# Mamba-style state-space block followed by a two-expert feed-forward block

A Trainium2 kernel in raw Bass, and a series of changes to it. Each change is traced through the code, then its result is given.

The kernel runs two blocks in raw engine streams, each over 8 passes of one batch pair (512 tokens). In mamba_block a pass normalises its input, projects it with matmuls on high and low parts, applies convolution taps on VectorE and steps through 32 attention slots. The gate, RMS norm, output projection, layer norm and residual of pass i - 1 run inside pass i (those of the last pass run behind the loop), and SP then stores o_sb into x1_dram. expert_block reads x1_dram, runs a Gelu expert and a Relu expert, keeps the one that the gate logits favour, normalises, adds the residual and writes out. Semaphores, most of them with awaited values that grow with the pass number, order the engines and DMAs.

## The inputs

The reference program's inputs, by name, type and shape:

~~~text
L0_attn_u: float32 [16, 256, 256]
L0_attn_W_in: float32 [4640, 256]
L0_attn_z_bias: float32 [256]
L0_attn_conv_w: float32 [4352, 4]
L0_attn_conv_b: float32 [4352]
L0_attn_D: float32 [32]
L0_attn_rms_w: float32 [256]
L0_attn_W_out: float32 [256, 256]
L0_ffn_Wg: float32 [2, 256]
L0_ffn_W0a: float32 [512, 256]
L0_ffn_b0a: float32 [512]
L0_ffn_W0b: float32 [256, 512]
L0_ffn_b0b: float32 [256]
L0_ffn_W1a: float32 [512, 256]
L0_ffn_b1a: float32 [512]
L0_ffn_W1b: float32 [256, 512]
L0_ffn_b1b: float32 [256]
~~~

## The kernel

This version passes the check below. Parts that the changes do not touch are left out, as marked.

~~~python
from contextlib import ExitStack
import concourse.bass as bass
import numpy as np
from concourse import mybir
F32 = mybir.dt.float32
F32R = mybir.dt.float32r
BF16 = mybir.dt.bfloat16
ALU = mybir.AluOpType
ACT = mybir.ActivationFunctionType
P = 128
BATCH, SEQ, DM = 16, 256, 256
HEADS, NSTATE, HDIM, TAPS = 32, 64, 8, 4
PAIRS = BATCH // 2
TOK = 2 * SEQ
NBC = TOK // P
KT = DM // P
XT = HEADS * HDIM // P
NT = HEADS * NSTATE // P
TILES = XT + 2 * NT
QUADS, QH, QT = 4, 8, 8
SLOTS = 2 * NT
ZA = DM + HEADS
FF = 2 * DM
FT = FF // P
EPS = 1e-5
LAG = 11
STEP = 4
GUARDS = P // STEP - 1
CSL = 3 * QH
HPT = CSL + 3 + GUARDS
def shared_jobs(first):
    jobs = ["XH0", "XH1"]
    for n in range(SLOTS):
        jobs += slot_jobs(n, first)
    return jobs
# ... lines 36 to 58 left out
JOBS = {True: shared_jobs(True), False: shared_jobs(False)}
TAIL_JOBS = ["BT30-", "BT31-", "ST3-", "YT0-", "YT1-", "OP0-", "OP1-"]
JOBS_FIRST, JOBS_EACH = len(JOBS[True]), len(JOBS[False])
# ... lines 62 to 85 left out
def mamba_block(nc, u, w_tiles, w_za, z_bias, conv_w, conv_b, d_skip, rms_w, w_out, mats, pick, marks, cs_dram, x1_dram):
    with ExitStack() as ctx:
        def sb(name, shape, dt=F32):
            return ctx.enter_context(nc.sbuf_tensor(name, shape, dt))
        def ps(name, shape=(P, 512)):
            return ctx.enter_context(nc.psum_tensor(name, list(shape), F32))
        def sem(name):
            return ctx.enter_context(nc.semaphore(name))
# ... lines 94 to 110 left out
        NL, NM = 4, 2
# ... lines 112 to 158 left out
        s_yg, s_sq, s_ms, s_rms, s_yn = sem("s_yg"), sem("s_sq"), sem("s_ms"), sem("s_rms"), sem("s_yn")
        s_ln2, s_ln2pow, s_x1, s_x1out, s_ures = sem("s_ln2"), sem("s_ln2pow"), sem("s_x1"), sem("s_x1out"), sem("s_ures")
        s_xn2, s_held = sem("s_xn2"), sem("s_held")
        u_p = u.rearrange("(i b) (c p) d -> i p (b c) d", b=2, p=P)
        x1_p = x1_dram.rearrange("i (k p) d -> i p k d", p=P)
        def of_pass(t, i):
            if isinstance(i, int):
                return t[i]
            return t[bass.ds(i, 1)].rearrange("o p k d -> (o p) k d")
# ... lines 168 to 173 left out
        def jobs_before(i):
            return i * JOBS_EACH + (JOBS_FIRST - JOBS_EACH)
# ... lines 176 to 187 left out
        def tile_of(n):
            return n % (2 * QT)
        WQ = TILES * P // 2
# ... lines 191 to 193 left out
        def _(sp_):
            w_src = w_tiles.rearrange("(k p) n -> p k n", p=P)
            sp_.dma_start(u_in[:], of_pass(u_p, 0)).then_inc(s_u, 16)
            sp_.dma_start(mats_sb[:], mats).then_inc(s_const, 16)
            sp_.dma_start(cw[:], conv_w).then_inc(s_const, 16)
            sp_.dma_start(cb[:], conv_b).then_inc(s_const, 16)
            sp_.dma_start(zb[:], z_bias.rearrange("(o n) -> o n", o=1).broadcast_to([P, DM])).then_inc(s_const, 16)
            sp_.dma_start(dsk[:], d_skip.rearrange("(o n) -> o n", o=1).broadcast_to([P, HEADS])).then_inc(s_const, 16)
            sp_.dma_start(rw[:], rms_w).then_inc(s_const, 16)
            sp_.dma_start(u_res[:, 0:2, :].rearrange("p a b -> p (a b)"),
                          w_out.rearrange("(k p) n -> p k n", p=P)).then_inc(s_wo, 16)
            sp_.dma_start(z_silu[:, 0:3, :].rearrange("p a b -> p (a b)")[:, 0:KT * ZA],
                          w_za.rearrange("(k p) n -> p k n", p=P)).then_inc(s_wo, 16)
            for c in range(4):
                if c >= 2:
                    sp_.wait_ge(s_wsplit, 2 * (c - 1))
                sp_.dma_start(stage[:, (c % 2) * WQ:(c % 2 + 1) * WQ],
                              w_src[:, c // 2, (c % 2) * WQ:(c % 2 + 1) * WQ]).then_inc(s_wld[c % 2], 16)
            def one_pass(i):
                first = isinstance(i, int)
                if not first:
                    sp_.wait_ge(s_ln, i * 13)
                    sp_.dma_start(u_in[:], of_pass(u_p, i)).then_inc(s_u, 16)
                sp_.wait_ge(s_parts, i * 3 + 3)
                sp_.sem_inc(s_held, 1)
                if not first:
                    sp_.wait_ge(s_dmov[0], i * 32)
                    sp_.wait_ge(s_dmov[1], i * 32)
                sp_.dma_start(cs_dram.rearrange("a h n -> h a n"), cs_parts[:]).then_inc(s_csst, 16)
                sp_.wait_ge(s_csst, i * 16 + 16)
                sp_.sem_inc(s_held, 1)
                if not first:
                    sp_.wait_ge(s_d, i * SLOTS)
                else:
                    sp_.wait_ge(s_pick, 48)
                for part in range(3):
                    sp_.dma_start(d_stat[part * QH:(part + 1) * QH],
                                  cs_dram[part].rearrange("(q k) n -> k q n", k=QH)).then_inc(s_dstat, 16)
                for q in range(QUADS):
                    if q == 2 and not first:
                        residual(i - 1, i)
                    if q >= 2 or not first:
                        sp_.wait_ge(s_d, i * SLOTS + QH * (q - 1))
                    sp_.dma_start(d_mov[CSL:CSL + 3, q % 2],
                                  cs_dram[:, q * QH:(q + 1) * QH, :]).then_inc(s_dmov[q % 2], 16)
                    if q == 2 and not first:
                        store(i - 1)
            def residual(i, body):
                sp_.wait_ge(s_zsilu, body + 1)
                sp_.dma_start(u_res[:], of_pass(u_p, i)).then_inc(s_ures, 16)
            def store(i):
                sp_.wait_ge(s_x1, i + 1)
                sp_.dma_start(of_pass(x1_p, i), o_sb[:]).then_inc(s_x1out, 16)
            sp_.sem_inc(s_x1out, 16)
            one_pass(0)
            with sp_.Fori(1, PAIRS) as i:
                one_pass(i)
            residual(PAIRS - 1, PAIRS - 1)
            store(PAIRS - 1)
            sp_.wait_ge(s_x1out, 16 * (PAIRS + 1))
        @block.tensor
        def _(pe):
            def split3(out, a, a2, b, b2, k, last, start=None):
                for m, (x, y) in enumerate(((a, b), (a, b2), (a2, b))):
                    r = nc.tensor.matmul(out, x, y, start=(k == 0 and m == 0), stop=(last and m == 2))
                return r
            def open_job(name, i):
                j = job(name, i)
                if not (isinstance(j, int) and j < 2):
                    pe.wait_ge(s_tdone, j - 1)
                return p_t[bank(name, i)]
            def norm_transposes(i):
                pe.wait_ge(s_ln, i * 13 + 13)
                for k in range(KT):
                    t = open_job(f"XH{k}", i)
                    for c in range(NBC):
                        r = nc.tensor.transpose(t[:, c * P:(c + 1) * P], u_norm[:, c, k * P:(k + 1) * P], ident)
                    r.then_inc(s_tfull, 1)
            def project(i, m):
                if not (isinstance(i, int) and i == 0 and m < 2):
                    pe.wait_ge(s_tap0, i * TILES + m - 1)
                if m == 0:
                    pe.wait_ge(s_tdone, job("XH1", i) + 1)
                for k in range(KT):
                    cols = slice(m * P, (m + 1) * P)
                    r = split3(p_proj[m % 2][:], w_hi[:, k, cols], w_lo[:, k, cols], xh_hi[:, k], xh_lo[:, k], k, k == KT - 1)
                r.then_inc(s_proj, 1)
            def project_za(i, c):
                t = open_job(f"ZA{c}", i)
                for k in range(KT):
                    cols = slice(c * P, (c + 1) * P)
                    r = split3(t[:, 0:ZA], xh_hi[:, k, cols], xh_lo[:, k, cols], za_hi[:, k], za_lo[:, k], k, k == KT - 1)
                r.then_inc(s_tfull, 1)
            def cumsums(i):
                t = open_job("CST", i)
                pe.wait_ge(s_sp, i + 1)
                for c in range(NBC):
                    r = nc.tensor.matmul(t[0:HEADS, c * P:(c + 1) * P], sp[:, c], upto, start=True, stop=True)
# ... lines 292 to 408 left out
            def one_pass(i):
                first = isinstance(i, int)
                norm_transposes(i)
                project(i, 0)
                project(i, 1)
                for n in range(SLOTS):
                    project(i, XT + n)
                    if n < NBC:
                        project_za(i, n)
                    if n == 6:
                        cumsums(i)
                    attend(n, i)
                    if not first:
                        if n == 15:
                            y_transposes(i - 1, i)
                        if n in (16, 17):
                            project_out(i - 1, n - 16, i)
# ... lines 426 to 466 left out
            def silu_x(i):
                v = xT[:].rearrange("p a b -> p (a b)")
                act.wait_ge(s_tap0, i * TILES + XT)
                nc.scalar.activation(v, v, ACT.Silu).then_inc(s_xsilu, 1)
# ... lines 471 to 505 left out
            def one_pass(i):
                first = isinstance(i, int)
                newest_tap(i, 0)
                newest_tap(i, 1)
                for n in range(SLOTS):
                    ahead = heads_at(n + 1, i) if n + 1 < SLOTS else (i, n + 1 - LAG)
                    if ahead:
                        decays(*ahead)
                    newest_tap(i, XT + n)
                    if n == 5:
                        softplus(i)
                    if n % QT == 1:
                        q = (n // QT - 1) % QUADS
                        if n > QT or not first:
                            silu_group(i if n > QT else i - 1, q)
                        if n == QT + 1:
                            silu_x(i)
                        if n == 2 * QT + 1:
                            silu_z(i)
                    if n == 12:
                        exp_cs(i)
                    if n == 13 and not first:
                        squares(i - 1)
# ... lines 529 to 537 left out
        def _(pool):
            pool.memset(mhalf[:], -0.5).then_inc(s_init, 1)
            pool.memset(states[:].rearrange("p a b c -> p (a b c)"), 0.0).then_inc(s_init, 1)
            pool.dma_start(d_stat[CSL:HPT], marks).then_inc(s_pick, 16)
            for half in range(2):
                pool.dma_start(d_mov[:, half], pick).then_inc(s_pick, 16)
            pool.wait_ge(s_init, 2)
            def causal(i, g):
                pool.wait_ge(s_exp, i * SLOTS + g + 1)
                pool.sem_inc(s_held, 1)
                v = decay[:, g % NL].rearrange("p (c l) -> p c l", c=NBC)
                pool.affine_select(out=v, in_=v, compare_op=ALU.is_ge, fill=0.0, base=0,
                                   pattern=[[0, NBC], [1, P]], channel_multiplier=-1).then_inc(s_mask, 1)
            def pow_of(out, src, done, ready, value, i):
                pool.wait_ge(ready, value)
                pool.tensor_tensor(out, src, mhalf[:], ALU.pow).then_inc(done, 1)
            def x_scaled(i):
                pool.wait_ge(s_tdone, job("XT1", i) + 1)
                if not isinstance(i, int):
                    pool.wait_ge(s_yev, i * 12)
                for b in range(2):
                    if b == 0:
                        pool.wait_ge(s_ecs, i + 1)
                    pool.tensor_tensor(x_dec[:, b].rearrange("p (h d) -> p h d", d=HDIM),
                                       x_tok[:, 2 * b].rearrange("p (h d) -> p h d", d=HDIM),
                                       e_cs[:, 2 * b].unsqueeze(2).broadcast_to([P, HEADS, HDIM]), ALU.mult)\
                        .then_inc(s_xdec if b else s_xskip, 1)
                for c in range(NBC):
                    pool.tensor_tensor(x_skip[:, c].rearrange("p (h d) -> p h d", d=HDIM),
                                       x_tok[:, c].rearrange("p (h d) -> p h d", d=HDIM),
                                       dsk[:].unsqueeze(2).broadcast_to([P, HEADS, HDIM]), ALU.mult)\
                        .then_inc(s_xskip, 1)
            def one_pass(i):
                first = isinstance(i, int)
                pow_of(rstd[:], ve[:], s_lnpow, s_ln, i * 13 + 9, i)
                for n in range(SLOTS):
                    ahead = heads_at(n + 1, i) if n + 1 < SLOTS else (i, n + 1 - LAG)
                    if ahead:
                        causal(*ahead)
                    if n == 12:
                        x_scaled(i)
                    if not first:
                        if n == 14:
                            pow_of(rms[:], ms[:], s_rms, s_ms, i, i)
                        if n == 18:
                            pow_of(rstd2[:], ve2[:], s_ln2pow, s_ln2, i * 9, i)
            one_pass(0)
            with pool.Fori(1, PAIRS) as i:
                one_pass(i)
            for n in range(LAG - 1):
                causal(PAIRS - 1, n + 1 - LAG + SLOTS)
            pow_of(rms[:], ms[:], s_rms, s_ms, PAIRS, PAIRS)
            pow_of(rstd2[:], ve2[:], s_ln2pow, s_ln2, PAIRS * 9, PAIRS)
        @block.vector
        def _(dve):
            def split_weights(c):
                dve.wait_ge(s_wld[c % 2], 16 * (c // 2 + 1))
                cols = slice((c % 2) * WQ, (c % 2 + 1) * WQ)
                raw = stage[:, cols]
                nc.vector.tensor_copy(w_hi[:, c // 2, cols], raw).then_inc(s_wsplit, 1)
                dve.wait_ge(s_wsplit, 2 * c + 1)
                nc.vector.tensor_tensor(w_lo[:, c // 2, cols], raw, w_hi[:, c // 2, cols].bitcast(F32),
                                        ALU.subtract).then_inc(s_wsplit, 1)
            def split_small():
                dve.wait_ge(s_const, 16 * 6)
                dve.wait_ge(s_wo, 32)
                wo = u_res[:, 0:2, :]
                for k in range(KT):
                    nc.vector.tensor_scalar(o_sb[:, k], wo[:, k], rw[:, k:k + 1], None, ALU.mult).then_inc(s_tc, 1)
                dve.wait_ge(s_tc, 2)
                nc.vector.tensor_copy(wo_hi[:].rearrange("p a b -> p (a b)"), o_sb[:, 0:2].rearrange("p a b -> p (a b)")).then_inc(s_tc, 1)
                za = z_silu[:, 0:3, :].rearrange("p a b -> p (a b)")[:, 0:KT * ZA]
                nc.vector.tensor_copy(za_hi[:].rearrange("p a b -> p (a b)"), za).then_inc(s_tc, 1)
                dve.wait_ge(s_tc, 4)
                nc.vector.tensor_tensor(wo_lo[:].rearrange("p a b -> p (a b)"), o_sb[:, 0:2].rearrange("p a b -> p (a b)"),
                                        wo_hi[:].rearrange("p a b -> p (a b)").bitcast(F32), ALU.subtract).then_inc(s_small, 1)
                nc.vector.tensor_tensor(za_lo[:].rearrange("p a b -> p (a b)"), za,
                                        za_hi[:].rearrange("p a b -> p (a b)").bitcast(F32), ALU.subtract).then_inc(s_small, 1)
            TC0 = 4
            def layernorm_in(i):
                dve.wait_ge(s_u, i * 16 + 16)
                if not isinstance(i, int):
                    dve.wait_ge(s_x1out, i * 16)
                    dve.wait_ge(s_tfull, jobs_before(i))
                for c in range(NBC):
                    nc.vector.bn_stats(stats[:, c], u_in[:, c]).then_inc(s_ln, 1)
                for c in range(NBC):
                    dve.wait_ge(s_ln, i * 13 + c + 1)
                    dve.sem_inc(s_held, 1)
                    nc.vector.bn_aggr(mv[:, c], stats[:, c]).then_inc(s_ln, 1)
                dve.wait_ge(s_ln, i * 13 + 8)
                nc.vector.tensor_scalar(ve[:], mv[:, :, 1], EPS, None, ALU.add).then_inc(s_ln, 1)
                dve.wait_ge(s_lnpow, i + 1)
                for c in range(NBC):
                    nc.vector.tensor_scalar(u_norm[:, c], u_in[:, c], mv[:, c, 0:1], rstd[:, c:c + 1],
                                            ALU.subtract, ALU.mult).then_inc(s_ln, 1)
            def take(name, i):
                dve.wait_ge(s_tfull, job(name, i) + 1)
                return p_t[bank(name, i)]
            def split_job(name, i, hi, lo, count):
                t = take(name, i)
                nc.vector.tensor_copy(hi, t[:]).then_inc(s_tc, 1)
                dve.wait_ge(s_tc, count)
                nc.vector.tensor_tensor(lo, t[:], hi.bitcast(F32), ALU.subtract).then_inc(s_tdone, 1)
            def take_norm(i):
                if not isinstance(i, int):
                    dve.wait_ge(s_proj, i * TILES)
                for k in range(KT):
                    base = i * 4 + (TC0 + k + 1 - 2) if not isinstance(i, int) else TC0 + k + 1
                    split_job(f"XH{k}", i, xh_hi[:, k], xh_lo[:, k], base)
            def take_za(i, c):
                t = take(f"ZA{c}", i)
                if not isinstance(i, int) and c == 0:
                    dve.wait_ge(s_zsilu, i)
                nc.vector.tensor_tensor(z_raw[:, c], t[:, 0:DM], zb[:], ALU.add)
                nc.vector.tensor_copy(a_log[:, c], t[:, DM:ZA]).then_inc(s_tdone, 1)
            def flat(t):
                return t[:].rearrange("p a b -> p (a b)")
            def abs_a(i):
                dve.wait_ge(s_tdone, job("ZA3", i) + 1)
                nc.vector.scalar_tensor_tensor(out=flat(a_abs), in0=flat(a_log), scalar=-1.0, in1=flat(a_log),
                                               op0=ALU.mult, op1=ALU.max).then_inc(s_abs, 1)
# ... lines 660 to 689 left out
            def take_b(i, q, h, body, tag):
                t = take(f"BT{q}{h}{tag}", body)
                nc.vector.tensor_copy(b_tok[:, h], t[:]).then_inc(s_tdone, 1)
# ... lines 693 to 695 left out
                    dve.wait_ge(s_yoff, i * QUADS + q)
                for e in range(2):
                    rows = slice(e * NSTATE, (e + 1) * NSTATE)
                    cols = slice(e * HDIM, (e + 1) * HDIM)
                    r = nc.vector.tensor_copy(states[rows, :, :, cols].rearrange("p a b c -> p (a b) c"),
                                              t[rows, 0:16 * HDIM].rearrange("p (a c) -> p a c", c=2 * HDIM)[:, :, cols])
                r.then_inc(s_tdone, 1)
            def taps(i, m, w):
                shift = TAPS - 1 - w
                dst = xT[:, m] if m < XT else bc[:, tile_of(m - XT)]
                d3 = dst.rearrange("p (b t) -> p b t", b=2)
                src = p_proj[m % 2][:].rearrange("p (b t) -> p b t", b=2)
                before, done = {2: (s_tap3, s_tap2), 1: (s_tap2, s_tap1), 0: (s_tap1, s_tap0)}[w]
                dve.wait_ge(before, i * TILES + m + 1)
                nc.vector.scalar_tensor_tensor(out=d3[:, :, shift:], in0=src[:, :, :SEQ - shift], scalar=cw[:, m, w:w + 1],
                                               in1=d3[:, :, shift:], op0=ALU.mult, op1=ALU.add).then_inc(done, 1)
            def mix(i, g):
                dve.wait_ge(s_mask, i * SLOTS + g + 1)
                dve.wait_ge(s_g, i * SLOTS + g + 1)
                if not (isinstance(i, int) and i == 0 and g < NM):
                    dve.wait_ge(s_y, i * SLOTS + g - NM + 1)
                nc.vector.tensor_tensor(mixed[:, g % NM], p_g[g % 2][:], decay[:, g % NL], ALU.mult).then_inc(s_m, 1)
            def take_y(i, q):
                dve.wait_ge(s_y, i * SLOTS + (q + 1) * QH)
                dve.wait_ge(s_yoff, i * QUADS + q + 1)
                dve.wait_ge(s_xskip, i * 5 + 5)
                cols = slice(q * QH * HDIM, (q + 1) * QH * HDIM)
                nc.vector.tensor_tensor(y_sum[:, :, cols], p_y[:, 0:256].rearrange("p (c n) -> p c n", c=NBC),
                                        x_skip[:, :, cols], ALU.add).then_inc(s_yev, 1)
                nc.vector.tensor_tensor(y_tmp[:].rearrange("p b (h d) -> p b h d", d=HDIM),
                                        p_y[:, 256:384].rearrange("p (b h d) -> p b h d", b=2, d=HDIM),
                                        e_cs[:, 1::2, q * QH:(q + 1) * QH].unsqueeze(3).broadcast_to([P, 2, QH, HDIM]),
                                        ALU.mult).then_inc(s_yev, 1)
                dve.wait_ge(s_yev, i * 12 + 3 * q + 2)
                nc.vector.tensor_tensor(y_sum[:, 1::2, cols], y_sum[:, 1::2, cols], y_tmp[:], ALU.add).then_inc(s_yev, 1)
            def gate(i):
                dve.wait_ge(s_yev, i * 12 + 12)
                dve.wait_ge(s_zsilu, i + 1)
                dve.wait_ge(s_x1out, i * 16 + 16)
                nc.vector.tensor_tensor(flat(yg), flat(y_sum), flat(z_silu), ALU.mult).then_inc(s_yg, 1)
            def mean_squares(i):
                dve.wait_ge(s_sq, i * 4 + 4)
                nc.vector.tensor_scalar(ms[:], ss[:], 1.0 / DM, EPS, ALU.mult, ALU.add).then_inc(s_ms, 1)
            def rms_norm(i):
                dve.wait_ge(s_rms, i + 1)
                for c in range(NBC):
                    nc.vector.tensor_scalar(yg[:, c], yg[:, c], rms[:, c:c + 1], None, ALU.mult).then_inc(s_yn, 1)
            def take_yT(i, body):
                for k in range(KT):
                    if isinstance(i, int):
                        count = TC0 + 4 * (PAIRS - 1) + 2 + k + 1
                    else:
                        count = body * 4 + (TC0 + k + 1)
                    split_job(f"YT{k}-", body, yT_hi[:, k], yT_lo[:, k], count)
            def take_out(i, h, body):
                t = take(f"OP{h}-", body)
                nc.vector.tensor_copy(o_sb[:, 2 * h:2 * h + 2].rearrange("p a b -> p (a b)"), t[:]).then_inc(s_tdone, 1)
            def layernorm_out(i, body):
                for c in range(NBC):
                    dve.wait_ge(s_tdone, job("OP1-", body) + 1)
                    nc.vector.bn_stats(stats2[:, c], o_sb[:, c]).then_inc(s_ln2, 1)
                for c in range(NBC):
                    dve.wait_ge(s_ln2, i * 9 + c + 1)
                    dve.sem_inc(s_held, 1)
                    nc.vector.bn_aggr(mv2[:, c], stats2[:, c]).then_inc(s_ln2, 1)
                dve.wait_ge(s_ln2, i * 9 + 8)
                nc.vector.tensor_scalar(ve2[:], mv2[:, :, 1], EPS, None, ALU.add).then_inc(s_ln2, 1)
            def residual_sum(i):
                dve.wait_ge(s_ln2pow, i + 1)
                for c in range(NBC):
                    nc.vector.tensor_scalar(o_sb[:, c], o_sb[:, c], mv2[:, c, 0:1], rstd2[:, c:c + 1],
                                            ALU.subtract, ALU.mult).then_inc(s_xn2, 1)
                dve.wait_ge(s_xn2, i * 4 + 4)
                dve.wait_ge(s_ures, i * 16 + 16)
                nc.vector.tensor_tensor(flat(o_sb), flat(o_sb), flat(u_res), ALU.add).then_inc(s_x1, 1)
            def slot_attention(n, i, tail=False):
                now = ((i - 1, n - LAG + SLOTS) if n < LAG else None) if tail else heads_at(n, i)
# ... lines 773 to 784 left out
            def one_pass(i):
                first = isinstance(i, int)
                layernorm_in(i)
                take_norm(i)
                for w in (2, 1, 0):
                    taps(i, 0, w)
                    taps(i, 1, w)
                for n in range(SLOTS):
                    taps(i, XT + n, 2)
                    if n:
                        taps(i, XT + n - 1, 0)
                    taps(i, XT + n, 1)
                    if n < NBC:
                        take_za(i, n)
                    if n == NBC:
                        abs_a(i)
                    if n == 5:
                        softplus_sum(i)
                    if n == 6:
                        take_cs(i)
                    if n == LAG:
                        take_x(i)
                    slot_attention(n, i)
                    if not first:
                        if n == 12:
                            gate(i - 1)
                        if n == 13:
                            mean_squares(i - 1)
                        if n == 14:
                            rms_norm(i - 1)
                        if n == 15:
                            take_yT(i - 1, i)
                        if n in (16, 17):
                            take_out(i - 1, n - 16, i)
                        if n == 17:
                            layernorm_out(i - 1, i)
                        if n == 19:
                            residual_sum(i - 1)
                taps(i, TILES - 1, 0)
# ... lines 824 to 836 left out
            take_out(PAIRS - 1, 1, PAIRS)
            layernorm_out(PAIRS - 1, PAIRS)
            residual_sum(PAIRS - 1)
def expert_block(nc, x1_dram, w_up, b_up, w_down, b_down, w_gate, mats, out):
    with ExitStack() as ctx:
        def sb(name, shape, dt=F32):
            return ctx.enter_context(nc.sbuf_tensor(name, shape, dt))
        def ps(name):
            return ctx.enter_context(nc.psum_tensor(name, [P, 512], F32))
        def sem(name):
            return ctx.enter_context(nc.semaphore(name))
        E = 2
        up_hi, up_lo = sb("up_hi", [P, E * KT, FF], F32R), sb("up_lo", [P, E * KT, FF], F32R)
        dn_hi, dn_lo = sb("dn_hi", [P, E * FT, DM], F32R), sb("dn_lo", [P, E * FT, DM], F32R)
        gt_hi, gt_lo = sb("gt_hi", [P, KT * E], F32R), sb("gt_lo", [P, KT * E], F32R)
        raw_up, raw_dn, raw_gt = sb("raw_up", [P, E * KT, FF]), sb("raw_dn", [P, E * FT, DM]), sb("raw_gt", [P, KT * E])
        ident = sb("f_ident", [P, P])
        bu = sb("bu", [P, E * FT])
        bd = sb("bd", [P, E, DM])
        x_in, x_norm, x_res = sb("x_in", [P, NBC, DM]), sb("x_norm", [P, NBC, DM]), sb("x_res", [P, NBC, DM])
        xh_hi, xh_lo = sb("f_xh_hi", [P, KT, TOK], F32R), sb("f_xh_lo", [P, KT, TOK], F32R)
        hid = sb("hid", [P, 2, TOK])
        h_hi, h_lo = sb("h_hi", [P, E * FT, TOK], F32R), sb("h_lo", [P, E * FT, TOK], F32R)
        y0, y1 = sb("y0", [P, NBC, DM]), sb("y1", [P, NBC, DM])
        first_wins, second_wins = sb("first_wins", [P, NBC]), sb("second_wins", [P, NBC])
        logits = sb("logits", [P, NBC, E])
        stats, mv = sb("f_stats", [P, NBC, 6]), sb("f_mv", [P, NBC, 2])
        ve, rstd = sb("f_ve", [P, NBC]), sb("f_rstd", [P, NBC])
        stats2, mv2 = sb("f_stats2", [P, NBC, 6]), sb("f_mv2", [P, NBC, 2])
        ve2, rstd2 = sb("f_ve2", [P, NBC]), sb("f_rstd2", [P, NBC])
        mhalf = sb("f_mhalf", [P, NBC])
        p_up = [ps("p_up0"), ps("p_up1")]
        p_dn = [[ps(f"p_dn{h}{e}") for e in range(E)] for h in range(2)]
        p_x, p_gt = ps("p_x"), ps("p_gt")
        f_wld, f_wsplit, f_x, f_ln, f_pow, f_init = (sem(n) for n in ("f_wld", "f_wsplit", "f_x", "f_ln", "f_pow", "f_init"))
        f_tr, f_xh, f_gl, f_gate = (sem(n) for n in ("f_tr", "f_xh", "f_gl", "f_gate"))
        f_up, f_act, f_h, f_hhi, f_dn, f_y = (sem(n) for n in ("f_up", "f_act", "f_h", "f_hhi", "f_dn", "f_y"))
        f_ln2, f_pow2, f_res, f_sum, f_out, f_comb = (sem(n) for n in ("f_ln2", "f_pow2", "f_res", "f_sum", "f_out", "f_comb"))
        f_nrm, f_held = sem("f_nrm"), sem("f_held")
        x1_p = x1_dram.rearrange("i (k p) d -> i p k d", p=P)
        out_p = out.rearrange("(i b) (c p) d -> i p (b c) d", b=2, p=P)
        def of_pass(t, i):
            if isinstance(i, int):
                return t[i]
            return t[bass.ds(i, 1)].rearrange("o p k d -> (o p) k d")
        def flat(t):
            return t[:].rearrange("p a b -> p (a b)")
        block = ctx.enter_context(nc.Block())
        def start_only(i, n=1):
            return isinstance(i, int) and i < n
        def run(eng, one_pass):
            one_pass(0)
            with eng.Fori(1, PAIRS - 1) as i:
                one_pass(i)
            one_pass(PAIRS - 1)
        def is_last(i):
            return isinstance(i, int) and i == PAIRS - 1
        @block.sync
        def _(sp_):
            sp_.dma_start(x_in[:], of_pass(x1_p, 0)).then_inc(f_x, 16)
            sp_.dma_start(raw_up[:], w_up.rearrange("e (k p) n -> p (e k) n", p=P)).then_inc(f_wld, 16)
            sp_.dma_start(raw_dn[:], w_down.rearrange("e (f p) n -> p (e f) n", p=P)).then_inc(f_wld, 16)
            sp_.dma_start(raw_gt[:], w_gate).then_inc(f_wld, 16)
            sp_.dma_start(ident[:], mats[:, 0:P]).then_inc(f_wld, 16)
            sp_.dma_start(bu[:], b_up).then_inc(f_wld, 16)
            sp_.dma_start(flat(bd), b_down.rearrange("(o n) -> o n", o=1).broadcast_to([P, E * DM])).then_inc(f_wld, 16)
            def one_pass(i):
                if not is_last(i):
                    sp_.wait_ge(f_ln, i * 13 + 13)
                    sp_.dma_start(x_in[:], of_pass(x1_p, i + 1)).then_inc(f_x, 16)
                if not start_only(i):
                    sp_.wait_ge(f_sum, i)
                sp_.dma_start(x_res[:], of_pass(x1_p, i)).then_inc(f_res, 16)
                sp_.wait_ge(f_sum, i + 1)
                sp_.dma_start(of_pass(out_p, i), y0[:]).then_inc(f_out, 16)
            run(sp_, one_pass)
            sp_.wait_ge(f_out, 16 * PAIRS)
        @block.tensor
        def _(pe):
            def split3(out_, a, a2, b, b2, first, last):
                for m, (x, y) in enumerate(((a, b), (a, b2), (a2, b))):
                    r = nc.tensor.matmul(out_, x, y, start=(first and m == 0), stop=(last and m == 2))
                return r
# ... lines 920 to 960 left out
            def one_pass(i):
                gate_logits(i)
                up(i)
                if not is_last(i):
                    transposes(i + 1)
                down(i)
# ... lines 967 to 970 left out
        @block.scalar
        def _(act):
            def one_pass(i):
                for m in range(E * FT):
                    act.wait_ge(f_up, i * (E * FT) + m + 1)
                    if not (start_only(i) and m < 2):
                        act.wait_ge(f_h, i * (E * FT) + m - 1)
                    nc.scalar.activation(hid[:, m % 2], p_up[m % 2][:], ACT.Gelu if m < FT else ACT.Relu,
                                         bias=bu[:, m:m + 1]).then_inc(f_act, 1)
            act.wait_ge(f_wld, 16 * 6)
            run(act, one_pass)
        @block.gpsimd
        def _(pool):
            def norm_pow(i):
                pool.wait_ge(f_ln, i * 13 + 9)
                pool.tensor_tensor(rstd[:], ve[:], mhalf[:], ALU.pow).then_inc(f_pow, 1)
            def one_pass(i):
                if not is_last(i):
                    norm_pow(i + 1)
                pool.wait_ge(f_ln2, i * 9 + 9)
                pool.tensor_tensor(rstd2[:], ve2[:], mhalf[:], ALU.pow).then_inc(f_pow2, 1)
            pool.memset(mhalf[:], -0.5).then_inc(f_init, 1)
            pool.wait_ge(f_init, 1)
            norm_pow(0)
            run(pool, one_pass)
        @block.vector
        def _(dve):
            def split(hi, lo, raw, n):
                nc.vector.tensor_copy(flat(hi) if len(hi.shape) == 3 else hi[:], raw).then_inc(f_wsplit, 1)
                dve.wait_ge(f_wsplit, n + 1)
                nc.vector.tensor_tensor(flat(lo) if len(lo.shape) == 3 else lo[:], raw,
                                        (flat(hi) if len(hi.shape) == 3 else hi[:]).bitcast(F32),
                                        ALU.subtract).then_inc(f_wsplit, 1)
            def norm_stats(i):
                dve.wait_ge(f_x, i * 16 + 16)
                for c in range(NBC):
                    nc.vector.bn_stats(stats[:, c], x_in[:, c]).then_inc(f_ln, 1)
                for c in range(NBC):
                    dve.wait_ge(f_ln, i * 13 + c + 1)
                    dve.sem_inc(f_held, 1)
                    nc.vector.bn_aggr(mv[:, c], stats[:, c]).then_inc(f_ln, 1)
                dve.wait_ge(f_ln, i * 13 + 8)
                nc.vector.tensor_scalar(ve[:], mv[:, :, 1], EPS, None, ALU.add).then_inc(f_ln, 1)
            def norm_apply(i):
                dve.wait_ge(f_pow, i + 1)
                if not start_only(i):
                    dve.wait_ge(f_tr, i * KT)
                for c in range(NBC):
                    nc.vector.tensor_scalar(x_norm[:, c], x_in[:, c], mv[:, c, 0:1], rstd[:, c:c + 1],
                                            ALU.subtract, ALU.mult).then_inc(f_ln, 1)
            def split_norm(i):
                if not start_only(i):
                    dve.wait_ge(f_up, i * (E * FT))
                for k in range(KT):
                    dve.wait_ge(f_tr, i * KT + k + 1)
                    nc.vector.tensor_copy(xh_hi[:, k], p_x[:]).then_inc(f_xh, 1)
                    dve.wait_ge(f_xh, i * 4 + 2 * k + 1)
                    nc.vector.tensor_tensor(xh_lo[:, k], p_x[:], xh_hi[:, k].bitcast(F32), ALU.subtract).then_inc(f_xh, 1)
            def gate(i):
                dve.wait_ge(f_gl, i + 1)
                nc.vector.tensor_copy(flat(logits), p_gt[:, 0:NBC * E]).then_inc(f_gate, 1)
                dve.wait_ge(f_gate, i * 3 + 1)
                nc.vector.tensor_tensor(first_wins[:], logits[:, :, 0], logits[:, :, 1], ALU.is_ge).then_inc(f_gate, 1)
                dve.wait_ge(f_gate, i * 3 + 2)
                nc.vector.tensor_scalar(second_wins[:], first_wins[:], -1.0, 1.0, ALU.mult, ALU.add).then_inc(f_gate, 1)
            def split_hidden(i, m):
                dve.wait_ge(f_act, i * (E * FT) + m + 1)
                if not start_only(i) and m % FT == 0:
                    dve.wait_ge(f_dn, (i - 1) * 4 + 2 * (m // FT) + 2)
                nc.vector.tensor_copy(h_hi[:, m], hid[:, m % 2]).then_inc(f_hhi, 1)
                dve.wait_ge(f_hhi, i * (E * FT) + m + 1)
                nc.vector.tensor_tensor(h_lo[:, m], hid[:, m % 2], h_hi[:, m].bitcast(F32), ALU.subtract).then_inc(f_h, 1)
            def combine(i):
                dve.wait_ge(f_gate, i * 3 + 3)
                if not start_only(i):
                    dve.wait_ge(f_out, i * 16)
                for h in range(2):
                    for e, y in enumerate((y0, y1)):
                        dve.wait_ge(f_dn, i * 4 + 2 * e + h + 1)
                        nc.vector.tensor_tensor(y[:, 2 * h:2 * h + 2], p_dn[h][e][:].rearrange("p (c n) -> p c n", c=2),
                                                bd[:, e].unsqueeze(1).broadcast_to([P, 2, DM]), ALU.add).then_inc(f_y, 1)
                n = i * 12
                for c in range(NBC):
                    dve.wait_ge(f_y, i * 4 + 2 * (c // 2) + 2)
                    nc.vector.tensor_scalar(y1[:, c], y1[:, c], second_wins[:, c:c + 1], None, ALU.mult).then_inc(f_comb, 1)
                for c in range(NBC):
                    dve.wait_ge(f_comb, i * 8 + c + 1)
                    nc.vector.scalar_tensor_tensor(out=y0[:, c], in0=y0[:, c], scalar=first_wins[:, c:c + 1],
                                                   in1=y1[:, c], op0=ALU.mult, op1=ALU.add).then_inc(f_comb, 1)
                for c in range(NBC):
                    dve.wait_ge(f_comb, i * 8 + 4 + c + 1)
                    nc.vector.bn_stats(stats2[:, c], y0[:, c]).then_inc(f_ln2, 1)
                for c in range(NBC):
                    dve.wait_ge(f_ln2, i * 9 + c + 1)
                    dve.sem_inc(f_held, 1)
                    nc.vector.bn_aggr(mv2[:, c], stats2[:, c]).then_inc(f_ln2, 1)
                dve.wait_ge(f_ln2, i * 9 + 8)
                nc.vector.tensor_scalar(ve2[:], mv2[:, :, 1], EPS, None, ALU.add).then_inc(f_ln2, 1)
                dve.wait_ge(f_pow2, i + 1)
                dve.wait_ge(f_res, i * 16 + 16)
                for c in range(NBC):
                    nc.vector.tensor_scalar(y1[:, c], y0[:, c], mv2[:, c, 0:1], rstd2[:, c:c + 1],
                                            ALU.subtract, ALU.mult).then_inc(f_nrm, 1)
                dve.wait_ge(f_nrm, i * 4 + 4)
                nc.vector.tensor_tensor(flat(y0), flat(y1), flat(x_res), ALU.add).then_inc(f_sum, 1)
            def one_pass(i):
                gate(i)
                for m in range(E * FT):
                    split_hidden(i, m)
                    if not is_last(i):
                        if m == 2:
                            norm_stats(i + 1)
                        if m == 4:
                            norm_apply(i + 1)
                if not is_last(i):
                    split_norm(i + 1)
                combine(i)
            norm_stats(0)
            norm_apply(0)
            split_norm(0)
            dve.wait_ge(f_wld, 16 * 6)
            split(up_hi, up_lo, flat(raw_up), 0)
            split(dn_hi, dn_lo, flat(raw_dn), 2)
            split(gt_hi, gt_lo, raw_gt[:], 4)
            run(dve, one_pass)
def kernel(L0_attn_u, L0_attn_W_in, L0_attn_z_bias, L0_attn_conv_w, L0_attn_conv_b, L0_attn_D, L0_attn_rms_w,
           L0_attn_W_out, L0_ffn_Wg, L0_ffn_W0a, L0_ffn_b0a, L0_ffn_W0b, L0_ffn_b0b, L0_ffn_W1a, L0_ffn_b1a,
           L0_ffn_W1b, L0_ffn_b1b):
    import concourse.bacc as bacc
    from concourse.bass_utils import run_bass_kernel_spmd
    a = np.asarray
    rows = lay_out()
    w_in = a(L0_attn_W_in)
# ... lines 1104 to 1126 left out
    t = {k: nc.dram_tensor(k, v.shape, F32, kind="ExternalInput").ap() for k, v in arrays.items()}
    out = nc.dram_tensor("out", (BATCH, SEQ, DM), F32, kind="ExternalOutput").ap()
    cs_dram = nc.dram_tensor("cs_dram", (3, HEADS, TOK), BF16, kind="Internal").ap()
    x1_dram = nc.dram_tensor("x1_dram", (PAIRS, TOK, DM), F32, kind="Internal").ap()
# ... lines 1131 to 1137 left out
~~~

## The check

Each version is built for the chip and then run in the instruction-level simulator with its race detector on. The run must end, and the outputs must be finite and agree with the reference within bounds. A version can fail by a data race (a PSUM bank conflict among them), a semaphore race, a deadlock, NaN or inf, wrong values, a read of memory that it has not written, or a refusal by the build. The simulator fills memory that was never written with NaN and refuses most reads of bytes that still belong to an earlier tile.

## Change 1, to the kernel above

~~~diff
--- before.py
+++ after.py
@@ -244,13 +244,12 @@
             def store(i):
                 sp_.wait_ge(s_x1, i + 1)
                 sp_.dma_start(of_pass(x1_p, i), o_sb[:]).then_inc(s_x1out, 16)
-            sp_.sem_inc(s_x1out, 16)
             one_pass(0)
             with sp_.Fori(1, PAIRS) as i:
                 one_pass(i)
             residual(PAIRS - 1, PAIRS - 1)
             store(PAIRS - 1)
-            sp_.wait_ge(s_x1out, 16 * (PAIRS + 1))
+            sp_.wait_ge(s_x1out, 16 * PAIRS)
         @block.tensor
         def _(pe):
             def split3(out, a, a2, b, b2, k, last, start=None):
@@ -617,7 +616,7 @@
             def layernorm_in(i):
                 dve.wait_ge(s_u, i * 16 + 16)
                 if not isinstance(i, int):
-                    dve.wait_ge(s_x1out, i * 16)
+                    dve.wait_ge(s_x1out, (i - 1) * 16)
                     dve.wait_ge(s_tfull, jobs_before(i))
                 for c in range(NBC):
                     nc.vector.bn_stats(stats[:, c], u_in[:, c]).then_inc(s_ln, 1)
@@ -731,7 +730,7 @@
             def gate(i):
                 dve.wait_ge(s_yev, i * 12 + 12)
                 dve.wait_ge(s_zsilu, i + 1)
-                dve.wait_ge(s_x1out, i * 16 + 16)
+                dve.wait_ge(s_x1out, i * 16)
                 nc.vector.tensor_tensor(flat(yg), flat(y_sum), flat(z_silu), ALU.mult).then_inc(s_yg, 1)
             def mean_squares(i):
                 dve.wait_ge(s_sq, i * 4 + 4)
~~~

The change drops the initial sem_inc of 16 on s_x1out and lowers by 16 the values awaited in layernorm_in, in gate and at the end of the sync stream. Two things are to be checked: whether every wait on s_x1out still stands for the same completed store, and whether the wait in layernorm_in is valid at the first loop pass, where its value is 0.

The loop calls `store(i - 1)` for stores 0 to 6, and the end calls `store(PAIRS - 1)`; each adds 16 to s_x1out. Without the initial 16, the count after store(j) is 16 * (j + 1). In pass i, layernorm_in asks (i - 1) * 16, and `gate(i - 1)` asks the same: stores 0 to i - 2. gate(7) asks 112, stores 0 to 6. The final wait asks 128, all eight.

With 16 more on both sides, the old values named the same stores. A later store cannot stand in for an earlier one: store(i - 1) waits for s_x1 at i, which residual_sum(i - 1) supplies at n == 19, behind gate at n == 12.

layernorm_in skips the wait when i is an int, so pass 0 has none. At i = 1 the value is 0, the semaphore starts at 0, and the comparison holds at once. Store(0) needs residual_sum(0), which follows layernorm_in(1) on VectorE, so no store exists yet that this wait would have to cover.

Verdict: it passes the check.

Result: the version passed the check.

## Change 2, on top of change 1

~~~diff
--- before.py
+++ after.py
@@ -244,6 +244,7 @@
             def store(i):
                 sp_.wait_ge(s_x1, i + 1)
                 sp_.dma_start(of_pass(x1_p, i), o_sb[:]).then_inc(s_x1out, 16)
+            sp_.sem_inc(s_x1out, 16)
             one_pass(0)
             with sp_.Fori(1, PAIRS) as i:
                 one_pass(i)
~~~

The change adds a sem_inc of 16 on s_x1out ahead of the sync engine's first pass and leaves every wait on that semaphore as it is. Two things are to be checked: whether the wait in gate still ensures that the previous store has finished reading o_sb before take_out writes it, and whether the final wait covers the last store into x1_dram.

After store(j) the count on s_x1out is now 16 + 16 * (j + 1), while gate(i) still asks i * 16, which is met by stores 0 to i - 2. Store(i - 1), the one reading o_sb, is left out. Inside the loop another line covers it: layernorm_in has awaited s_u for a u_in load queued behind that store. Both span 128 partitions, hence all 16 engines, and the Trainium skill's DMA page says a semaphore increment lands only after every earlier write of its engine.

For the last pair no u_in load follows. gate(7) asks 112 = 16 + 6 * 16, met by stores 0 to 5, while store(6) raises the count to 128. Behind store(6) come a d_mov load over 3 partitions, hence 3 engines, and the u_res load, which the printed lines await only in residual_sum, behind gate. So gate(7) makes the write that its wait on s_x1out guards, yg, with store(6) unordered. The allocations of yg and o_sb are among the lines left out: if they share bytes, as the place of that wait suggests, the data race is at this write, and otherwise at take_out's write of o_sb, which has no wait on s_x1out of its own.

The final wait, 128 = 16 + 7 * 16, likewise misses store(7). That store needs residual_sum(7), behind gate(7), so the gate fault is met first.

Verdict: it fails with a data race.

Result: the version failed with a data race.

~~~text
RaceCondition: Single-core race (core 0)
WRITE(u_norm) without proper synchronization with prior op READ(u_norm) that updates s_x1out to 128, but this WRITE only waited on s_x1out >= 112. The prior op is SDMA packets on HWDGE queue of SP (qSPDynamicHW) engines 0,1,2,3,4,5,6,7,8,9,10,11,12,13,14,15 (#96 on engine 0).
Prior Instruction I-138 :  SP DMACopy wait:S[s_x1]>=R[SP_SP___fori_83_i_snap_86] out=[dt.float32@x1_dram_set:R[SP_tmp_130][[256, 128], [32768, 4], [1, 256]], R64[SP_bcreg1_lo:SP_bcreg1_hi]] in=[dt.float32@u_norm_set:[[1024, 128], [256, 4], [1, 256]], R64[SP_bcreg1_lo:SP_bcreg1_hi]] queue=qSPDynamicHW mode=Copy oob_is_err=True cce_op=AluOpType.bypass single_packet=False ant_dge_precooked=True  update:S[s_x1out]+=16
[cut]
~~~

## Change 3, to the kernel above

~~~diff
--- before.py
+++ after.py
@@ -617,7 +617,7 @@
             def layernorm_in(i):
                 dve.wait_ge(s_u, i * 16 + 16)
                 if not isinstance(i, int):
-                    dve.wait_ge(s_x1out, i * 16)
+                    dve.wait_ge(s_x1out, (i - 1) * 16)
                     dve.wait_ge(s_tfull, jobs_before(i))
                 for c in range(NBC):
                     nc.vector.bn_stats(stats[:, c], u_in[:, c]).then_inc(s_ln, 1)
~~~

The change lowers the value that layernorm_in awaits on s_x1out in the loop from i * 16 to (i - 1) * 16, with the initial sem_inc kept. Two things are to be checked: whether nothing written between layernorm_in and gate touches bytes that a store still in flight reads, and whether the wait in gate completes the previous store before take_out writes o_sb.

With the initial 16, the count after store(j) is 16 * (j + 2), so layernorm_in(i) now asks only for stores 0 to i - 3. Store(i - 2) was issued in SP's pass i - 1, ahead of the u_in load of pass i on the same queue. layernorm_in opens with `dve.wait_ge(s_u, i * 16 + 16)`, which needs all 16 increments of each of the i + 1 loads. Store and load both span 128 partitions, so both use all 16 engines. The Trainium skill's DMA page says a semaphore increment lands only after every earlier write from its engine, so store(i - 2) is finished when s_u arrives.

Store(i - 1) waits for s_x1 at i, raised by residual_sum(i - 1) at n == 19, behind gate at n == 12. Between layernorm_in and gate no store is in flight.

`gate(i - 1)` asks (i - 1) * 16 + 16 = i * 16, the initial 16 plus stores 0 to i - 2. take_out follows at n == 16 and 17 on the same stream. gate(7) asks 128, which takes store(6). Each write of o_sb therefore follows the previous store.

Verdict: it passes the check.

Result: the version passed the check.
